# A change to a kernel

A Trainium2 kernel in Tile for eight cores. Each change is traced through the code before it is run; then its result is given, and at the end why.

## The reference

~~~python
import numpy as np
import jax
import jax.numpy as jnp
def _softmax(x, axis=-1):
    return jax.nn.softmax(x, axis=axis)
def _gelu(x):
    return jax.nn.gelu(x, approximate=True)
def _silu(x):
    return jax.nn.silu(x)
def _sigmoid(x):
    return jax.nn.sigmoid(x)
def _layernorm(x, axis=-1, eps=1e-05):
    m = jnp.mean(x, axis=axis, keepdims=True)
    v = jnp.var(x, axis=axis, keepdims=True)
    return (x - m) / jnp.sqrt(v + eps)
def _scatter_add(tgt, idx, src, axis=0):
    return tgt.at[idx].add(src)
def _segment_sum(src, seg, n):
    return jax.ops.segment_sum(src, seg, n)
kernel_name = 'mk_adj_preln_d2_adj_r2_fa68f9'
def setup_float32(seed: int=0):
    np.random.seed(seed)
    _w = jnp.asarray
    def _rec_inputs():
        import jax
        import jax.numpy as jnp
        _gk = jax.random.key(0)
        x = 7.34e-05 + 1 * jax.random.normal(jax.random.fold_in(_gk, 1), (16, 512, 256), jnp.float32)
        _a = jax.random.bernoulli(jax.random.fold_in(_gk, 2), 0.03125, (512, 512))
        _a = jnp.logical_or(_a, jnp.swapaxes(_a, -1, -2))
        _a = jnp.logical_or(_a, jnp.eye(512, dtype=bool))
        _af = _a.astype(jnp.float32)
        adj = _af
        return (x, adj)
    x, adj = _rec_inputs()
    def _L0_gnn_setup():
        import jax, jax.numpy as jnp
        import numpy as np
        B, N, D, H = (16, 1025, 256, 8)
        LN_EPS = 1e-05
        def _make_mask(key, n):
            n_proto = n - 1
            adj = jax.random.bernoulli(key, 0.03, (n_proto, n_proto)).astype(jnp.float32)
            adj = jnp.clip(adj + adj.T + jnp.eye(n_proto, dtype=jnp.float32), 0.0, 1.0)
            mask = jnp.zeros((n, n), dtype=jnp.float32)
            mask = mask.at[0, :].set(1.0).at[:, 0].set(1.0)
            mask = mask.at[1:, 1:].set(adj)
            return mask
        key = jax.random.key(0)
        ks = jax.random.split(key, 7)
        s = 1.0 / np.sqrt(D)
        return {'x': jax.random.normal(ks[0], (B, N, D), dtype=jnp.float32), 'w_qkv': jax.random.uniform(ks[1], (D, 3 * D), dtype=jnp.float32, minval=-s, maxval=s), 'w_proj': jax.random.uniform(ks[2], (D, D), dtype=jnp.float32, minval=-s, maxval=s), 'b_proj': jnp.zeros((D,), dtype=jnp.float32), 'ln_gamma': jnp.ones((D,), dtype=jnp.float32), 'ln_beta': jnp.zeros((D,), dtype=jnp.float32), 'attn_mask': _make_mask(ks[3], N)}
    _L0_gnn_all = _L0_gnn_setup()
    _L0_gnn_in = {k: v for k, v in _L0_gnn_all.items() if k in ('w_qkv', 'w_proj', 'b_proj', 'ln_gamma', 'ln_beta')}
    del _L0_gnn_all
    def _L1_gnn_setup():
        import jax, jax.numpy as jnp
        import numpy as np
        B, N, D, H = (4, 1024, 256, 8)
        HD = D // H
        key = jax.random.key(0)
        ks = jax.random.split(key, 10)
        x = jax.random.normal(ks[0], (B, N, D), dtype=jnp.float32)
        adj = (jax.random.uniform(ks[1], (N, N)) < 0.1).astype(jnp.float32)
        s = 1.0 / np.sqrt(D)
        Wq = jax.random.normal(ks[2], (D, D), dtype=jnp.float32) * s
        Wk = jax.random.normal(ks[3], (D, D), dtype=jnp.float32) * s
        Wv = jax.random.normal(ks[4], (D, D), dtype=jnp.float32) * s
        Wo = jax.random.normal(ks[5], (D, D), dtype=jnp.float32) * s
        bq = jnp.zeros((D,), jnp.float32)
        bk = jnp.zeros((D,), jnp.float32)
        bv = jnp.zeros((D,), jnp.float32)
        bo = jnp.zeros((D,), jnp.float32)
        return {'x': x, 'adj': adj, 'Wq': Wq, 'bq': bq, 'Wk': Wk, 'bk': bk, 'Wv': Wv, 'bv': bv, 'Wo': Wo, 'bo': bo}
    _L1_gnn_all = _L1_gnn_setup()
    _L1_gnn_in = {k: v for k, v in _L1_gnn_all.items() if k in ('Wq', 'bq', 'Wk', 'bk', 'Wv', 'bv', 'Wo', 'bo')}
    del _L1_gnn_all
    return {'x': x, 'adj': adj, 'L0_gnn_w_qkv': _L0_gnn_in['w_qkv'], 'L0_gnn_w_proj': _L0_gnn_in['w_proj'], 'L0_gnn_b_proj': _L0_gnn_in['b_proj'], 'L0_gnn_ln_gamma': _L0_gnn_in['ln_gamma'], 'L0_gnn_ln_beta': _L0_gnn_in['ln_beta'], 'L1_gnn_Wq': _L1_gnn_in['Wq'], 'L1_gnn_bq': _L1_gnn_in['bq'], 'L1_gnn_Wk': _L1_gnn_in['Wk'], 'L1_gnn_bk': _L1_gnn_in['bk'], 'L1_gnn_Wv': _L1_gnn_in['Wv'], 'L1_gnn_bv': _L1_gnn_in['bv'], 'L1_gnn_Wo': _L1_gnn_in['Wo'], 'L1_gnn_bo': _L1_gnn_in['bo']}
def reference_float32(x, adj, L0_gnn_w_qkv, L0_gnn_w_proj, L0_gnn_b_proj, L0_gnn_ln_gamma, L0_gnn_ln_beta, L1_gnn_Wq, L1_gnn_bq, L1_gnn_Wk, L1_gnn_bk, L1_gnn_Wv, L1_gnn_bv, L1_gnn_Wo, L1_gnn_bo):
    import jax
    import jax.numpy as jnp
    def _L0_gnn_ref(x, w_qkv, w_proj, b_proj, ln_gamma, ln_beta, attn_mask):
        import jax, jax.numpy as jnp
        import numpy as np
        B, N, D, H = (16, 1025, 256, 8)
        LN_EPS = 1e-05
        def _make_mask(key, n):
            n_proto = n - 1
            adj = jax.random.bernoulli(key, 0.03, (n_proto, n_proto)).astype(jnp.float32)
            adj = jnp.clip(adj + adj.T + jnp.eye(n_proto, dtype=jnp.float32), 0.0, 1.0)
            mask = jnp.zeros((n, n), dtype=jnp.float32)
            mask = mask.at[0, :].set(1.0).at[:, 0].set(1.0)
            mask = mask.at[1:, 1:].set(adj)
            return mask
        b, n, d = x.shape
        hd = d // H
        scale = hd ** (-0.5)
        qkv = (x @ w_qkv).reshape(b, n, 3, H, hd).transpose(2, 0, 3, 1, 4)
        q, k, v = (qkv[0], qkv[1], qkv[2])
        attn = jnp.einsum('bhnd,bhmd->bhnm', q, k) * scale
        attn = jnp.where(attn_mask[None, None] == 0, -jnp.inf, attn)
        attn = jax.nn.softmax(attn, axis=-1)
        o = jnp.einsum('bhnm,bhmd->bhnd', attn, v).transpose(0, 2, 1, 3).reshape(b, n, d)
        o = o @ w_proj + b_proj
        mu = jnp.mean(o, axis=-1, keepdims=True)
        var = jnp.mean(jnp.square(o - mu), axis=-1, keepdims=True)
        ln = (o - mu) * jax.lax.rsqrt(var + LN_EPS) * ln_gamma + ln_beta
        return o + ln
    def _L1_gnn_ref(x, adj, Wq, bq, Wk, bk, Wv, bv, Wo, bo):
        import jax, jax.numpy as jnp
        import numpy as np
        B, N, D, H = (4, 1024, 256, 8)
        HD = D // H
        b, n, d = x.shape
        q = (x @ Wq + bq).reshape(b, n, H, HD)
        k = (x @ Wk + bk).reshape(b, n, H, HD)
        v = (x @ Wv + bv).reshape(b, n, H, HD)
        scores = jnp.einsum('bqhd,bkhd->bhqk', q, k) / jnp.sqrt(jnp.float32(HD))
        scores = scores + (1.0 - adj)[None, None, :, :] * -1000000000.0
        attn = jax.nn.softmax(scores, axis=-1)
        out = jnp.einsum('bhqk,bkhd->bqhd', attn, v).reshape(b, n, d)
        return out @ Wo + bo
    h = jnp.maximum(_layernorm(x, axis=-1), 0.0)
    x = x + _L0_gnn_ref(h, L0_gnn_w_qkv, L0_gnn_w_proj, L0_gnn_b_proj, L0_gnn_ln_gamma, L0_gnn_ln_beta, adj)
    h = jnp.maximum(_layernorm(x, axis=-1), 0.0)
    x = x + _L1_gnn_ref(h, adj, L1_gnn_Wq, L1_gnn_bq, L1_gnn_Wk, L1_gnn_bk, L1_gnn_Wv, L1_gnn_bv, L1_gnn_Wo, L1_gnn_bo)
    return x
_drawn_inputs = setup_float32
def setup_float32(seed=0):
    import zlib
    import numpy as np
    out = dict(_drawn_inputs(seed))
    spreads = {'L0_gnn_b_proj': (0.0, 0.1),
     'L0_gnn_ln_gamma': (1.0, 0.2),
     'L0_gnn_ln_beta': (0.0, 0.1),
     'L1_gnn_bq': (0.0, 0.8),
     'L1_gnn_bk': (0.0, 0.8),
     'L1_gnn_bv': (0.0, 0.1),
     'L1_gnn_bo': (0.0, 0.1)}
    factors = {'L1_gnn_Wq': 4.149, 'L1_gnn_Wk': 3.932}
    for name, (base, spread) in spreads.items():
        noise = np.random.default_rng([zlib.crc32(name.encode()), seed]).standard_normal(out[name].shape)
        drawn = base * np.exp(spread * noise) if base else spread * noise
        out[name] = jnp.asarray(drawn.astype(out[name].dtype))
    for name, factor in factors.items():
        out[name] = (out[name] * factor).astype(out[name].dtype)
    return out
def setup_inputs():
    return {k: jnp.asarray(v).astype(jnp.bfloat16) for k, v in setup_float32(0).items()}
def reference(**inputs):
    out = reference_float32(**{k: v.astype(jnp.float32) for k, v in inputs.items()})
    return jax.tree.map(lambda v: v.astype(jnp.bfloat16), out)
~~~

## The kernel

This version passes the check below.

~~~python
import concourse.bass as bass
import concourse.tile as tile
from concourse import mybir
F32 = mybir.dt.float32
BF16 = mybir.dt.bfloat16
ALU = mybir.AluOpType
AF = mybir.ActivationFunctionType
SCALE = 32.0 ** -0.5
EPS = 1e-5
def input_shard_spec():
    return {"x": (("core_a", "core_b", "hbm"), None, None)}
def kernel(tc, ins, outs):
    nc = tc.nc
    out = outs[0]
    with (
        tc.sbuf_pool(name="const", bufs=1) as cp,
        tc.sbuf_pool(name="work", bufs=2) as wp,
        tc.psum_pool(name="ps_s", bufs=2) as ps_s,
        tc.psum_pool(name="ps_o", bufs=1) as ps_o,
        tc.psum_pool(name="ps_m", bufs=2) as ps_m,
    ):
        xs = [cp.tile([128, 4, 256], BF16, name=f"x{b}") for b in range(2)]
        nc.sync.dma_start(out=xs[0][:], in_=ins["x"][0].rearrange("(p t) d -> p t d", t=4))
        W = {}
        wqkv = cp.tile([128, 2, 768], BF16, name="wqkv")
        nc.scalar.dma_start(out=wqkv[:], in_=ins["L0_gnn_w_qkv"][:].rearrange("(c p) n -> p c n", p=128))
        adj = cp.tile([128, 4, 512], BF16, name="adj")
        nc.sync.dma_start(out=adj[:], in_=ins["adj"][:].rearrange("(p t) d -> p t d", t=4))
        nc.sync.dma_start(out=xs[1][:], in_=ins["x"][1].rearrange("(p t) d -> p t d", t=4))
        for n in ("L0_gnn_w_proj", "L1_gnn_Wq", "L1_gnn_Wk", "L1_gnn_Wv", "L1_gnn_Wo"):
            W[n] = cp.tile([128, 2, 256], BF16, name="w" + n)
            nc.gpsimd.dma_start(out=W[n][:], in_=ins[n][:].rearrange("(c p) n -> p c n", p=128))
        bc = {}
        for n in ("L0_gnn_b_proj", "L0_gnn_ln_gamma", "L0_gnn_ln_beta", "L1_gnn_bv", "L1_gnn_bo"):
            bc[n] = cp.tile([128, 256], BF16, name="b" + n)
            nc.gpsimd.dma_start(out=bc[n][:], in_=ins[n][:].unsqueeze(0).broadcast_to([128, 256]))
        bcol = {}
        for n in ("L1_gnn_bq", "L1_gnn_bk"):
            raw = cp.tile([128, 2], BF16, name="r" + n)
            nc.gpsimd.dma_start(out=raw[:], in_=ins[n][:].rearrange("(c p) -> p c", p=128), )
            bcol[n] = cp.tile([128, 2], F32, name="c" + n)
            nc.gpsimd.tensor_copy(bcol[n][:], raw[:])
        ident = cp.tile([128, 128], BF16, name="ident")
        nc.gpsimd.memset(ident[:], 0.0)
        nc.gpsimd.affine_select(out=ident[:], in_=ident[:], compare_op=ALU.not_equal, fill=1.0,
                                base=0, pattern=[[-1, 128]], channel_multiplier=1)
        mhalf = cp.tile([128, 4], F32, name="mhalf")
        nc.gpsimd.memset(mhalf[:], -0.5)
        vaug = {}
        for b in range(2):
            vaug[b] = cp.tile([128, 4, 8, 33], BF16, name=f"vaug{b}")
            nc.gpsimd.memset(vaug[b][:, :, :, 32:33], 1.0)
        maskT = cp.tile([128, 4, 512], BF16, name="maskT")
        for kt in range(4):
            mp = ps_m.tile([128, 4, 128], BF16, name="mp", tag="m")
            for t in range(4):
                nc.tensor.transpose(mp[:, t, :], adj[:, t, :].rearrange("p (a k) -> p a k", k=4)[:, :, kt], ident[:])
            nc.vector.tensor_copy(maskT[:, kt, :], mp[:].rearrange("p t a -> p (t a)"))
        def rstd_of(mv, tag):
            ve = wp.tile([128, 4], F32, name="ve" + tag, tag="ve")
            nc.gpsimd.tensor_scalar(ve[:], mv[:, :, 1], EPS, None, ALU.add)
            rstd = wp.tile([128, 4], F32, name="rstd" + tag, tag="rstd")
            nc.gpsimd.tensor_tensor(rstd[:], ve[:], mhalf[:], ALU.pow)
            nmr = wp.tile([128, 4], F32, name="nmr" + tag, tag="nmr")
            nc.vector.scalar_tensor_tensor(nmr[:], mv[:, :, 0], -1.0, rstd[:], ALU.mult, ALU.mult)
            return rstd, nmr
        def stats(src, tag):
            mv = wp.tile([128, 4, 2], F32, name="mv" + tag, tag="mv")
            for t in range(4):
                st = wp.tile([128, 6], F32, name="st", tag="st", bufs=4)
                nc.vector.bn_stats(st[:], src[:, t, :])
                nc.vector.bn_aggr(mv[:, t, :], st[:])
            return mv
        def prologue(l, b, X):
            tag = f"{l}{b}"
            mv = stats(X, tag)
            rstd, nmr = rstd_of(mv, tag)
            h = wp.tile([128, 4, 256], BF16, name="h" + tag, tag="h")
            for t in range(4):
                nc.gpsimd.tensor_scalar(h[:, t, :], X[:, t, :], rstd[:, t:t + 1], nmr[:, t:t + 1], ALU.mult, ALU.add)
            hp = ps_m.tile([128, 2, 512], BF16, name="hp", tag="m")
            for t in range(4):
                for c in range(2):
                    nc.tensor.transpose(hp[:, c, t * 128:(t + 1) * 128], h[:, t, c * 128:(c + 1) * 128], ident[:])
            hT = wp.tile([128, 2, 512], BF16, name="hT" + tag, tag="hT")
            nc.vector.tensor_scalar(hT[:], hp[:], 0.0, None, ALU.max)
            qT = wp.tile([128, 2, 512], BF16, name="qT" + tag, tag="qT")
            kT = wp.tile([128, 2, 512], BF16, name="kT" + tag, tag="kT")
            for g in range(2):
                for dst, nm, off in ((qT, "q", 0), (kT, "k", 256)):
                    pp = ps_m.tile([128, 512], F32, name="pp", tag="m")
                    for c in range(2):
                        if l == 0:
                            w = wqkv[:, c, off + g * 128: off + (g + 1) * 128]
                        else:
                            w = W["L1_gnn_W" + nm][:, c, g * 128:(g + 1) * 128]
                        nc.tensor.matmul(pp[:], w, hT[:, c, :], start=(c == 0), stop=(c == 1))
                    if l == 0:
                        if nm == "q":
                            nc.scalar.activation(dst[:, g, :], pp[:], AF.Identity)
                        else:
                            nc.vector.tensor_copy(dst[:, g, :], pp[:])
                    else:
                        bia = bcol["L1_gnn_b" + nm][:, g:g + 1]
                        if nm == "q":
                            nc.scalar.activation(dst[:, g, :], pp[:], AF.Identity, bias=bia)
                        else:
                            nc.vector.tensor_scalar(dst[:, g, :], pp[:], bia, None, ALU.add)
            va = vaug[b]
            for tp in range(2):
                vp = ps_m.tile([128, 2, 256], F32, name="vp", tag="m")
                for j in range(2):
                    t = tp * 2 + j
                    for c in range(2):
                        w = wqkv[:, c, 512:768] if l == 0 else W["L1_gnn_Wv"][:, c, :]
                        nc.tensor.matmul(vp[:, j, :], hT[:, c, t * 128:(t + 1) * 128], w, start=(c == 0), stop=(c == 1))
                for j in range(2):
                    t = tp * 2 + j
                    dst = va[:, t, :, 0:32]
                    src = vp[:, j, :].rearrange("p (h d) -> p h d", d=32)
                    if l == 0:
                        nc.vector.tensor_copy(dst, src)
                    else:
                        nc.vector.tensor_tensor(dst, src, bc["L1_gnn_bv"][:].rearrange("p (h d) -> p h d", d=32), ALU.add)
            return qT, kT, va
        def attention(l, b, qT, kT, va):
            osb = wp.tile([128, 4, 256], BF16, name=f"osb{l}{b}", tag="osb")
            for g in range(2):
                O = ps_o.tile([128, 4, 256], F32, name="O", tag="O")
                for kt in range(4):
                    P = wp.tile([128, 4, 512], BF16, name="P", tag="P", bufs=4)
                    for hp in range(2):
                        S = ps_s.tile([128, 2, 512], F32, name="S", tag="S")
                        for j in range(2):
                            h = hp * 2 + j
                            nc.tensor.matmul(S[:, j, :], kT[32 * h:32 * h + 32, g, kt * 128:(kt + 1) * 128],
                                             qT[32 * h:32 * h + 32, g, :], start=True, stop=True)
                        nc.scalar.activation(P[:, 2 * hp:2 * hp + 2, :], S[:], AF.Exp, scale=SCALE)
                    eng = nc.vector
                    eng.tensor_tensor(P[:], P[:], maskT[:, kt, :].unsqueeze(1).broadcast_to([128, 4, 512]), ALU.mult)
                    for qt in range(4):
                        for h in range(4):
                            nc.tensor.matmul(O[:, qt, h * 33:(h + 1) * 33], P[:, h, qt * 128:(qt + 1) * 128],
                                             va[:, kt, 4 * g + h, :], start=(kt == 0 and qt % 2 == 0 and h == 0),
                                             stop=(kt == 3), skip_group_check=True)
                rz = wp.tile([128, 4, 4], F32, name="rz", tag="rz")
                Ov = O[:, :, 0:132].rearrange("p q (h d) -> p q h d", d=33)
                nc.vector.reciprocal(rz[:], Ov[:, :, :, 32])
                for qq in range(4):
                    nc.vector.tensor_tensor(osb[:, qq, g * 128:(g + 1) * 128].rearrange("p (h d) -> p h d", d=32),
                                            Ov[:, qq, :, 0:32], rz[:, qq, :].unsqueeze(2).broadcast_to([128, 4, 32]), ALU.mult)
            return osb
        def project(osb, w):
            op = ps_m.tile([128, 2, 512], BF16, name="op", tag="m")
            for t in range(4):
                for c in range(2):
                    nc.tensor.transpose(op[:, c, t * 128:(t + 1) * 128], osb[:, t, c * 128:(c + 1) * 128], ident[:])
            oT = wp.tile([128, 2, 512], BF16, name="oT", tag="oT")
            nc.vector.tensor_copy(oT[:], op[:])
            res = []
            for tp in range(2):
                pr = ps_m.tile([128, 2, 256], F32, name="pr", tag="m")
                for j in range(2):
                    t = tp * 2 + j
                    for c in range(2):
                        nc.tensor.matmul(pr[:, j, :], oT[:, c, t * 128:(t + 1) * 128], w[:, c, :], start=(c == 0), stop=(c == 1))
                yield tp, pr
        xb = {}
        def bcast2(ap):
            return ap.unsqueeze(1).broadcast_to([128, 2, 256])
        def epi0(b, osb):
            o = wp.tile([128, 4, 256], F32, name=f"o{b}", tag="o")
            for tp, pr in project(osb, W["L0_gnn_w_proj"]):
                nc.vector.tensor_tensor(o[:, 2 * tp:2 * tp + 2, :], pr[:], bcast2(bc["L0_gnn_b_proj"][:]), ALU.add)
            mv = stats(o, f"e{b}")
            rstd, nmr = rstd_of(mv, f"e{b}")
            z = wp.tile([128, 4, 256], BF16, name=f"z{b}", tag="z")
            xo = wp.tile([128, 4, 256], F32, name=f"xo{b}", tag="xo")
            x1 = cp.tile([128, 4, 256], F32, name=f"x1_{b}")
            nc.gpsimd.tensor_tensor(xo[:], o[:], xb[b][:], ALU.add)
            for t in range(4):
                nc.gpsimd.tensor_scalar(z[:, t, :], o[:, t, :], rstd[:, t:t + 1], nmr[:, t:t + 1], ALU.mult, ALU.add)
            nc.vector.tensor_tensor(z[:], z[:], bc["L0_gnn_ln_gamma"][:].unsqueeze(1).broadcast_to([128, 4, 256]), ALU.mult)
            nc.vector.tensor_tensor(x1[:], z[:], xo[:], ALU.add)
            return x1
        every = [cp.tile([128, 8, 1024], BF16, name=f"every{b}") for b in range(2)]
        def epi1(b, osb, x1b):
            fin = wp.tile([128, 4, 256], BF16, name=f"fin{b}", tag="fin")
            for tp, pr in project(osb, W["L1_gnn_Wo"]):
                nc.vector.tensor_tensor(fin[:, 2 * tp:2 * tp + 2, :], pr[:], x1b[:, 2 * tp:2 * tp + 2, :], ALU.add)
            return fin
        for b in range(2):
            xb[b] = cp.tile([128, 4, 256], F32, name=f"xb{b}")
            nc.gpsimd.tensor_tensor(xb[b][:], xs[b][:], bc["L0_gnn_ln_beta"][:].unsqueeze(1).broadcast_to([128, 4, 256]), ALU.add)
        q0 = prologue(0, 0, xs[0])
        q1 = prologue(0, 1, xs[1])
        x1, qk = {}, {}
        osb0 = attention(0, 0, *q0)
        x1[0] = epi0(0, osb0)
        qk[0] = prologue(1, 0, x1[0])
        osb1 = attention(0, 1, *q1)
        x1[1] = epi0(1, osb1)
        qk[1] = prologue(1, 1, x1[1])
        fins = []
        for b in range(2):
            x1b = cp.tile([128, 4, 256], F32, name=f"x1b{b}")
            nc.gpsimd.tensor_tensor(x1b[:], x1[b][:], bc["L1_gnn_bo"][:].unsqueeze(1).broadcast_to([128, 4, 256]), ALU.add)
            osb = attention(1, b, *qk[b])
            fin = epi1(b, osb, x1b)
            with tc.collective(replica_groups=[list(range(8))], shared_outs=[every[b][:]], sems=1) as cc:
                (recv,) = cc.sems
                inc = cc.remote_dma_broadcast_einops(every[b][:], fin[:].rearrange("p t d -> p (t d)"), remote_sem=recv, repeat="R p f -> S p R f")
                cc.wait_inc(recv, inc, acquire=[every[b][:]])
            nc.sync.dma_start(out=out[:].rearrange("(r b) (p t) d -> b p r (t d)", b=2, t=4)[b], in_=every[b][:])
~~~

## The check

Each version is built for the chip and then run in the instruction-level simulator with its race detector on. The run must end, and the outputs must be finite and agree with the reference within bounds. A version can fail by a data race, a semaphore race, a deadlock, NaN or inf, wrong values, a read of memory that it has not written, or a refusal by the build. The simulator fills memory that was never written with NaN and refuses most reads of bytes that still belong to an earlier tile. Tile gives a tile its slot at its first write; tiles of one tag take their slots in the order in which the code first writes them, while other ready work may be reordered; a deadlock over slots is found when the kernel is built.

## Change 1, to the kernel above

~~~diff
--- before.py
+++ after.py
@@ -7,8 +7,11 @@
 AF = mybir.ActivationFunctionType
 SCALE = 32.0 ** -0.5
 EPS = 1e-5
+NEG = -1.0e9
 def input_shard_spec():
     return {"x": (("core_a", "core_b", "hbm"), None, None)}
+def mask_on_pe(l, b, hf, g, kp):
+    return kp == 1 and g == 0
 def kernel(tc, ins, outs):
     nc = tc.nc
     out = outs[0]
@@ -16,30 +19,43 @@
         tc.sbuf_pool(name="const", bufs=1) as cp,
         tc.sbuf_pool(name="work", bufs=2) as wp,
         tc.psum_pool(name="ps_s", bufs=2) as ps_s,
-        tc.psum_pool(name="ps_o", bufs=1) as ps_o,
+        tc.psum_pool(name="ps_o", bufs=2) as ps_o,
         tc.psum_pool(name="ps_m", bufs=2) as ps_m,
     ):
         xs = [cp.tile([128, 4, 256], BF16, name=f"x{b}") for b in range(2)]
-        nc.sync.dma_start(out=xs[0][:], in_=ins["x"][0].rearrange("(p t) d -> p t d", t=4))
+        xv = [ins["x"][b].rearrange("(p t) d -> p t d", t=4) for b in range(2)]
+        wqkv = cp.tile([128, 2, 768], BF16, name="wqkv")
+        adj = cp.tile([128, 4, 512], BF16, name="adj")
+        nc.sync.dma_start(out=xs[0][:, 0:2, :], in_=xv[0][:, 0:2, :])
+        nc.scalar.dma_start(out=xs[0][:, 2:4, :], in_=xv[0][:, 2:4, :])
+        nc.sync.dma_start(out=wqkv[:], in_=ins["L0_gnn_w_qkv"][:].rearrange("(c p) n -> p c n", p=128))
+        nc.scalar.dma_start(out=adj[:], in_=ins["adj"][:].rearrange("(p t) d -> p t d", t=4))
+        nc.sync.dma_start(out=xs[1][:], in_=xv[1])
         W = {}
-        wqkv = cp.tile([128, 2, 768], BF16, name="wqkv")
-        nc.scalar.dma_start(out=wqkv[:], in_=ins["L0_gnn_w_qkv"][:].rearrange("(c p) n -> p c n", p=128))
-        adj = cp.tile([128, 4, 512], BF16, name="adj")
-        nc.sync.dma_start(out=adj[:], in_=ins["adj"][:].rearrange("(p t) d -> p t d", t=4))
-        nc.sync.dma_start(out=xs[1][:], in_=ins["x"][1].rearrange("(p t) d -> p t d", t=4))
         for n in ("L0_gnn_w_proj", "L1_gnn_Wq", "L1_gnn_Wk", "L1_gnn_Wv", "L1_gnn_Wo"):
             W[n] = cp.tile([128, 2, 256], BF16, name="w" + n)
-            nc.gpsimd.dma_start(out=W[n][:], in_=ins[n][:].rearrange("(c p) n -> p c n", p=128))
         bc = {}
         for n in ("L0_gnn_b_proj", "L0_gnn_ln_gamma", "L0_gnn_ln_beta", "L1_gnn_bv", "L1_gnn_bo"):
             bc[n] = cp.tile([128, 256], BF16, name="b" + n)
-            nc.gpsimd.dma_start(out=bc[n][:], in_=ins[n][:].unsqueeze(0).broadcast_to([128, 256]))
-        bcol = {}
+        bcol, braw = {}, {}
         for n in ("L1_gnn_bq", "L1_gnn_bk"):
-            raw = cp.tile([128, 2], BF16, name="r" + n)
-            nc.gpsimd.dma_start(out=raw[:], in_=ins[n][:].rearrange("(c p) -> p c", p=128), )
+            braw[n] = cp.tile([128, 2], BF16, name="r" + n)
             bcol[n] = cp.tile([128, 2], F32, name="c" + n)
-            nc.gpsimd.tensor_copy(bcol[n][:], raw[:])
+        def ldw(n):
+            nc.sync.dma_start(out=W[n][:], in_=ins[n][:].rearrange("(c p) n -> p c n", p=128))
+        def ldb(n):
+            nc.sync.dma_start(out=bc[n][:], in_=ins[n][:].unsqueeze(0).broadcast_to([128, 256]))
+        ldb("L0_gnn_ln_beta")
+        ldw("L0_gnn_w_proj")
+        ldb("L0_gnn_b_proj")
+        ldb("L0_gnn_ln_gamma")
+        for n in ("L1_gnn_Wq", "L1_gnn_Wk", "L1_gnn_Wv"):
+            ldw(n)
+        for n in ("L1_gnn_bq", "L1_gnn_bk"):
+            nc.sync.dma_start(out=braw[n][:], in_=ins[n][:].rearrange("(c p) -> p c", p=128))
+        ldb("L1_gnn_bv")
+        ldw("L1_gnn_Wo")
+        ldb("L1_gnn_bo")
         ident = cp.tile([128, 128], BF16, name="ident")
         nc.gpsimd.memset(ident[:], 0.0)
         nc.gpsimd.affine_select(out=ident[:], in_=ident[:], compare_op=ALU.not_equal, fill=1.0,
@@ -50,54 +66,80 @@
         for b in range(2):
             vaug[b] = cp.tile([128, 4, 8, 33], BF16, name=f"vaug{b}")
             nc.gpsimd.memset(vaug[b][:, :, :, 32:33], 1.0)
+        for n in ("L1_gnn_bq", "L1_gnn_bk"):
+            nc.gpsimd.tensor_copy(bcol[n][:], braw[n][:])
         maskT = cp.tile([128, 4, 512], BF16, name="maskT")
-        for kt in range(4):
-            mp = ps_m.tile([128, 4, 128], BF16, name="mp", tag="m")
-            for t in range(4):
-                nc.tensor.transpose(mp[:, t, :], adj[:, t, :].rearrange("p (a k) -> p a k", k=4)[:, :, kt], ident[:])
-            nc.vector.tensor_copy(maskT[:, kt, :], mp[:].rearrange("p t a -> p (t a)"))
-        def rstd_of(mv, tag):
-            ve = wp.tile([128, 4], F32, name="ve" + tag, tag="ve")
-            nc.gpsimd.tensor_scalar(ve[:], mv[:, :, 1], EPS, None, ALU.add)
-            rstd = wp.tile([128, 4], F32, name="rstd" + tag, tag="rstd")
-            nc.gpsimd.tensor_tensor(rstd[:], ve[:], mhalf[:], ALU.pow)
-            nmr = wp.tile([128, 4], F32, name="nmr" + tag, tag="nmr")
+        maskB = cp.tile([128, 4, 512], BF16, name="maskB")
+        def masks():
+            for kt in range(4):
+                mp = ps_m.tile([128, 4, 128], BF16, name="mp", tag="m")
+                for t in range(4):
+                    nc.tensor.transpose(mp[:, t, :], adj[:, t, :].rearrange("p (a k) -> p a k", k=4)[:, :, kt], ident[:])
+                nc.vector.tensor_copy(maskT[:, kt, :], mp[:].rearrange("p t a -> p (t a)"))
+                nc.gpsimd.tensor_scalar(maskB[:, kt, :], maskT[:, kt, :], -NEG, NEG, ALU.mult, ALU.add)
+        def rstd_of(mv, tag, on_pool=True):
+            n = 2
+            ve = wp.tile([128, n], F32, name="ve" + tag, tag="ve")
+            rstd = wp.tile([128, n], F32, name="rstd" + tag, tag="rstd", bufs=3)
+            nc.gpsimd.tensor_scalar(ve[:], mv[:, :, 1], 1.0, EPS, ALU.mult, ALU.add)
+            nc.gpsimd.tensor_tensor(rstd[:], ve[:], mhalf[:, 0:n], ALU.pow)
+            nmr = wp.tile([128, n], F32, name="nmr" + tag, tag="nmr", bufs=3)
             nc.vector.scalar_tensor_tensor(nmr[:], mv[:, :, 0], -1.0, rstd[:], ALU.mult, ALU.mult)
             return rstd, nmr
         def stats(src, tag):
-            mv = wp.tile([128, 4, 2], F32, name="mv" + tag, tag="mv")
-            for t in range(4):
+            mv = wp.tile([128, 2, 2], F32, name="mv" + tag, tag="mv", bufs=3)
+            for t in range(2):
                 st = wp.tile([128, 6], F32, name="st", tag="st", bufs=4)
                 nc.vector.bn_stats(st[:], src[:, t, :])
                 nc.vector.bn_aggr(mv[:, t, :], st[:])
             return mv
-        def prologue(l, b, X):
-            tag = f"{l}{b}"
+        class Pro:
+            pass
+        def pro_half(l, b, X, hf, pr):
+            if hf == 0:
+                pr.hT = wp.tile([128, 2, 512], BF16, name=f"hT{l}{b}", tag="hT")
+            tag = f"{l}{b}{hf}"
             mv = stats(X, tag)
             rstd, nmr = rstd_of(mv, tag)
-            h = wp.tile([128, 4, 256], BF16, name="h" + tag, tag="h")
-            for t in range(4):
-                nc.gpsimd.tensor_scalar(h[:, t, :], X[:, t, :], rstd[:, t:t + 1], nmr[:, t:t + 1], ALU.mult, ALU.add)
-            hp = ps_m.tile([128, 2, 512], BF16, name="hp", tag="m")
-            for t in range(4):
+            h = wp.tile([128, 2, 256], BF16, name="h" + tag, tag="h", bufs=3)
+            eng = nc.vector if (l == 0 and b == 0) else nc.gpsimd
+            for t in range(2):
+                eng.tensor_scalar(h[:, t, :], X[:, t, :], rstd[:, t:t + 1], nmr[:, t:t + 1], ALU.mult, ALU.add)
+            hp = ps_m.tile([128, 2, 256], BF16, name="hp", tag="m")
+            for t in range(2):
                 for c in range(2):
                     nc.tensor.transpose(hp[:, c, t * 128:(t + 1) * 128], h[:, t, c * 128:(c + 1) * 128], ident[:])
-            hT = wp.tile([128, 2, 512], BF16, name="hT" + tag, tag="hT")
-            nc.vector.tensor_scalar(hT[:], hp[:], 0.0, None, ALU.max)
-            qT = wp.tile([128, 2, 512], BF16, name="qT" + tag, tag="qT")
-            kT = wp.tile([128, 2, 512], BF16, name="kT" + tag, tag="kT")
+            nc.vector.tensor_scalar(pr.hT[:, :, hf * 256:(hf + 1) * 256], hp[:], 0.0, None, ALU.max)
+        def pro_v(l, b, hf, pr):
+            va = vaug[b]
+            vp = ps_m.tile([128, 2, 256], F32, name="vp", tag="m")
+            for j in range(2):
+                t = hf * 2 + j
+                for c in range(2):
+                    w = wqkv[:, c, 512:768] if l == 0 else W["L1_gnn_Wv"][:, c, :]
+                    nc.tensor.matmul(vp[:, j, :], pr.hT[:, c, t * 128:(t + 1) * 128], w, start=(c == 0), stop=(c == 1))
+            dst = va[:, 2 * hf:2 * hf + 2, :, 0:32]
+            src = vp[:].rearrange("p t (h d) -> p t h d", d=32)
+            if l == 0:
+                nc.vector.tensor_copy(dst, src)
+            else:
+                bv = bc["L1_gnn_bv"][:].rearrange("p (h d) -> p h d", d=32).unsqueeze(1).broadcast_to([128, 2, 8, 32])
+                nc.vector.tensor_tensor(dst, src, bv, ALU.add)
+        def pro_qk(l, b, pr):
+            pr.qT = wp.tile([128, 2, 512], BF16, name=f"qT{l}{b}", tag="qT")
+            pr.kT = wp.tile([128, 2, 512], BF16, name=f"kT{l}{b}", tag="kT")
             for g in range(2):
-                for dst, nm, off in ((qT, "q", 0), (kT, "k", 256)):
+                for dst, nm, off in ((pr.qT, "q", 0), (pr.kT, "k", 256)):
                     pp = ps_m.tile([128, 512], F32, name="pp", tag="m")
                     for c in range(2):
                         if l == 0:
                             w = wqkv[:, c, off + g * 128: off + (g + 1) * 128]
                         else:
                             w = W["L1_gnn_W" + nm][:, c, g * 128:(g + 1) * 128]
-                        nc.tensor.matmul(pp[:], w, hT[:, c, :], start=(c == 0), stop=(c == 1))
+                        nc.tensor.matmul(pp[:], w, pr.hT[:, c, :], start=(c == 0), stop=(c == 1))
                     if l == 0:
                         if nm == "q":
-                            nc.scalar.activation(dst[:, g, :], pp[:], AF.Identity)
+                            nc.scalar.copy(dst[:, g, :], pp[:])
                         else:
                             nc.vector.tensor_copy(dst[:, g, :], pp[:])
                     else:
@@ -106,109 +148,120 @@
                             nc.scalar.activation(dst[:, g, :], pp[:], AF.Identity, bias=bia)
                         else:
                             nc.vector.tensor_scalar(dst[:, g, :], pp[:], bia, None, ALU.add)
+        def attn_half(l, b, hf, pr):
             va = vaug[b]
-            for tp in range(2):
-                vp = ps_m.tile([128, 2, 256], F32, name="vp", tag="m")
-                for j in range(2):
-                    t = tp * 2 + j
-                    for c in range(2):
-                        w = wqkv[:, c, 512:768] if l == 0 else W["L1_gnn_Wv"][:, c, :]
-                        nc.tensor.matmul(vp[:, j, :], hT[:, c, t * 128:(t + 1) * 128], w, start=(c == 0), stop=(c == 1))
-                for j in range(2):
-                    t = tp * 2 + j
-                    dst = va[:, t, :, 0:32]
-                    src = vp[:, j, :].rearrange("p (h d) -> p h d", d=32)
-                    if l == 0:
-                        nc.vector.tensor_copy(dst, src)
-                    else:
-                        nc.vector.tensor_tensor(dst, src, bc["L1_gnn_bv"][:].rearrange("p (h d) -> p h d", d=32), ALU.add)
-            return qT, kT, va
-        def attention(l, b, qT, kT, va):
-            osb = wp.tile([128, 4, 256], BF16, name=f"osb{l}{b}", tag="osb")
+            oT = wp.tile([128, 2, 256], BF16, name=f"oT{l}{b}{hf}", tag="oT")
+            q0 = hf * 256
             for g in range(2):
-                O = ps_o.tile([128, 4, 256], F32, name="O", tag="O")
-                for kt in range(4):
-                    P = wp.tile([128, 4, 512], BF16, name="P", tag="P", bufs=4)
+                O = ps_o.tile([128, 2, 256], F32, name="O", tag="O")
+                for kp in range(2):
+                    pe_mask = mask_on_pe(l, b, hf, g, kp)
+                    P = wp.tile([128, 4, 2, 256], BF16, name="P", tag="P", bufs=6)
+                    mk = maskT[:, 2 * kp:2 * kp + 2, q0:q0 + 256]
                     for hp in range(2):
-                        S = ps_s.tile([128, 2, 512], F32, name="S", tag="S")
-                        for j in range(2):
-                            h = hp * 2 + j
-                            nc.tensor.matmul(S[:, j, :], kT[32 * h:32 * h + 32, g, kt * 128:(kt + 1) * 128],
-                                             qT[32 * h:32 * h + 32, g, :], start=True, stop=True)
-                        nc.scalar.activation(P[:, 2 * hp:2 * hp + 2, :], S[:], AF.Exp, scale=SCALE)
-                    eng = nc.vector
-                    eng.tensor_tensor(P[:], P[:], maskT[:, kt, :].unsqueeze(1).broadcast_to([128, 4, 512]), ALU.mult)
-                    for qt in range(4):
+                        S = ps_s.tile([128, 2, 2, 256], F32, name="S", tag="S")
+                        if pe_mask:
+                            for j in range(2):
+                                nc.tensor.matmul(S[:, j, :, :], ident[:], maskB[:, 2 * kp:2 * kp + 2, q0:q0 + 256],
+                                                 start=True, stop=False, skip_group_check=True)
+                        for k2 in range(2):
+                            kt = kp * 2 + k2
+                            for j in range(2):
+                                h = hp * 2 + j
+                                nc.tensor.matmul(S[:, j, k2, :], pr.kT[32 * h:32 * h + 32, g, kt * 128:(kt + 1) * 128],
+                                                 pr.qT[32 * h:32 * h + 32, g, q0:q0 + 256],
+                                                 start=(not pe_mask and k2 == 0), stop=True, skip_group_check=True)
+                        nc.scalar.activation(P[:, 2 * hp:2 * hp + 2, :, :], S[:], AF.Exp, scale=SCALE)
+                    if not pe_mask:
+                        nc.vector.tensor_tensor(P[:, 0:3], P[:, 0:3], mk.unsqueeze(1).broadcast_to([128, 3, 2, 256]), ALU.mult)
+                        nc.gpsimd.tensor_tensor(P[:, 3], P[:, 3], mk, ALU.mult)
+                    for k2 in range(2):
+                        kt = kp * 2 + k2
                         for h in range(4):
-                            nc.tensor.matmul(O[:, qt, h * 33:(h + 1) * 33], P[:, h, qt * 128:(qt + 1) * 128],
-                                             va[:, kt, 4 * g + h, :], start=(kt == 0 and qt % 2 == 0 and h == 0),
-                                             stop=(kt == 3), skip_group_check=True)
-                rz = wp.tile([128, 4, 4], F32, name="rz", tag="rz")
+                            for j in range(2):
+                                nc.tensor.matmul(O[:, j, h * 33:(h + 1) * 33], P[:, h, k2, j * 128:(j + 1) * 128],
+                                                 va[:, kt, 4 * g + h, :],
+                                                 start=(kp == 0 and k2 == 0 and j == 0 and h == 0),
+                                                 stop=(kp == 1 and k2 == 1), skip_group_check=True)
+                rz = wp.tile([128, 2, 4], F32, name="rz", tag="rz")
                 Ov = O[:, :, 0:132].rearrange("p q (h d) -> p q h d", d=33)
                 nc.vector.reciprocal(rz[:], Ov[:, :, :, 32])
-                for qq in range(4):
-                    nc.vector.tensor_tensor(osb[:, qq, g * 128:(g + 1) * 128].rearrange("p (h d) -> p h d", d=32),
-                                            Ov[:, qq, :, 0:32], rz[:, qq, :].unsqueeze(2).broadcast_to([128, 4, 32]), ALU.mult)
-            return osb
-        def project(osb, w):
-            op = ps_m.tile([128, 2, 512], BF16, name="op", tag="m")
-            for t in range(4):
+                osb = wp.tile([128, 2, 128], BF16, name="osb", tag="osb")
+                nc.vector.tensor_tensor(osb[:].rearrange("p q (h d) -> p q h d", d=32), Ov[:, :, :, 0:32],
+                                        rz[:].unsqueeze(3).broadcast_to([128, 2, 4, 32]), ALU.mult)
+                op = ps_m.tile([128, 256], BF16, name="op", tag="m")
+                for j in range(2):
+                    nc.tensor.transpose(op[:, j * 128:(j + 1) * 128], osb[:, j, :], ident[:])
+                nc.vector.tensor_copy(oT[:, g, :], op[:])
+            return oT
+        def project(oT, w):
+            pr = ps_m.tile([128, 2, 256], F32, name="pr", tag="m")
+            for j in range(2):
                 for c in range(2):
-                    nc.tensor.transpose(op[:, c, t * 128:(t + 1) * 128], osb[:, t, c * 128:(c + 1) * 128], ident[:])
-            oT = wp.tile([128, 2, 512], BF16, name="oT", tag="oT")
-            nc.vector.tensor_copy(oT[:], op[:])
-            res = []
-            for tp in range(2):
-                pr = ps_m.tile([128, 2, 256], F32, name="pr", tag="m")
-                for j in range(2):
-                    t = tp * 2 + j
-                    for c in range(2):
-                        nc.tensor.matmul(pr[:, j, :], oT[:, c, t * 128:(t + 1) * 128], w[:, c, :], start=(c == 0), stop=(c == 1))
-                yield tp, pr
-        xb = {}
-        def bcast2(ap):
-            return ap.unsqueeze(1).broadcast_to([128, 2, 256])
-        def epi0(b, osb):
-            o = wp.tile([128, 4, 256], F32, name=f"o{b}", tag="o")
-            for tp, pr in project(osb, W["L0_gnn_w_proj"]):
-                nc.vector.tensor_tensor(o[:, 2 * tp:2 * tp + 2, :], pr[:], bcast2(bc["L0_gnn_b_proj"][:]), ALU.add)
-            mv = stats(o, f"e{b}")
-            rstd, nmr = rstd_of(mv, f"e{b}")
-            z = wp.tile([128, 4, 256], BF16, name=f"z{b}", tag="z")
-            xo = wp.tile([128, 4, 256], F32, name=f"xo{b}", tag="xo")
-            x1 = cp.tile([128, 4, 256], F32, name=f"x1_{b}")
-            nc.gpsimd.tensor_tensor(xo[:], o[:], xb[b][:], ALU.add)
-            for t in range(4):
+                    nc.tensor.matmul(pr[:, j, :], oT[:, c, j * 128:(j + 1) * 128], w[:, c, :], start=(c == 0), stop=(c == 1))
+            return pr
+        def b2(t):
+            return t[:].unsqueeze(1).broadcast_to([128, 2, 256])
+        xb, x1, x1b = {}, {}, {}
+        def epi0(b, hf, oT):
+            t0 = 2 * hf
+            pr = project(oT, W["L0_gnn_w_proj"])
+            o = wp.tile([128, 2, 256], F32, name=f"o{b}{hf}", tag="o")
+            nc.vector.tensor_tensor(o[:], pr[:], b2(bc["L0_gnn_b_proj"]), ALU.add)
+            mv = stats(o, f"e{b}{hf}")
+            rstd, nmr = rstd_of(mv, f"e{b}{hf}")
+            z = wp.tile([128, 2, 256], BF16, name=f"z{b}{hf}", tag="z")
+            xo = wp.tile([128, 2, 256], F32, name=f"xo{b}{hf}", tag="xo")
+            X1 = cp.tile([128, 2, 256], F32, name=f"x1_{b}{hf}")
+            nc.gpsimd.tensor_tensor(xo[:], o[:], xb[b][:, t0:t0 + 2, :], ALU.add)
+            for t in range(2):
                 nc.gpsimd.tensor_scalar(z[:, t, :], o[:, t, :], rstd[:, t:t + 1], nmr[:, t:t + 1], ALU.mult, ALU.add)
-            nc.vector.tensor_tensor(z[:], z[:], bc["L0_gnn_ln_gamma"][:].unsqueeze(1).broadcast_to([128, 4, 256]), ALU.mult)
-            nc.vector.tensor_tensor(x1[:], z[:], xo[:], ALU.add)
-            return x1
-        every = [cp.tile([128, 8, 1024], BF16, name=f"every{b}") for b in range(2)]
-        def epi1(b, osb, x1b):
-            fin = wp.tile([128, 4, 256], BF16, name=f"fin{b}", tag="fin")
-            for tp, pr in project(osb, W["L1_gnn_Wo"]):
-                nc.vector.tensor_tensor(fin[:, 2 * tp:2 * tp + 2, :], pr[:], x1b[:, 2 * tp:2 * tp + 2, :], ALU.add)
-            return fin
-        for b in range(2):
+            nc.vector.tensor_tensor(z[:], z[:], b2(bc["L0_gnn_ln_gamma"]), ALU.mult)
+            nc.vector.tensor_tensor(X1[:], z[:], xo[:], ALU.add)
+            return X1
+        every = {(b, hf): cp.tile([128, 8, 512], BF16, name=f"every{b}{hf}") for b in range(2) for hf in range(2)}
+        outv = out[:].rearrange("(r b) (p t) d -> b p r (t d)", b=2, t=4)
+        def epi1(b, hf, oT):
+            pr = project(oT, W["L1_gnn_Wo"])
+            fin = wp.tile([128, 2, 256], BF16, name=f"fin{b}{hf}", tag="fin")
+            nc.vector.tensor_tensor(fin[:], pr[:], x1b[b, hf][:], ALU.add)
+            ev = every[b, hf]
+            with tc.collective(replica_groups=[list(range(8))], shared_outs=[ev[:]], sems=1) as cc:
+                (recv,) = cc.sems
+                inc = cc.remote_dma_broadcast_einops(ev[:], fin[:].rearrange("p t d -> p (t d)"), remote_sem=recv, repeat="R p f -> S p R f")
+                cc.wait_inc(recv, inc, acquire=[ev[:]])
+            nc.sync.dma_start(out=outv[b][:, :, hf * 512:(hf + 1) * 512], in_=ev[:])
+        def make_xb(b):
             xb[b] = cp.tile([128, 4, 256], F32, name=f"xb{b}")
             nc.gpsimd.tensor_tensor(xb[b][:], xs[b][:], bc["L0_gnn_ln_beta"][:].unsqueeze(1).broadcast_to([128, 4, 256]), ALU.add)
-        q0 = prologue(0, 0, xs[0])
-        q1 = prologue(0, 1, xs[1])
-        x1, qk = {}, {}
-        osb0 = attention(0, 0, *q0)
-        x1[0] = epi0(0, osb0)
-        qk[0] = prologue(1, 0, x1[0])
-        osb1 = attention(0, 1, *q1)
-        x1[1] = epi0(1, osb1)
-        qk[1] = prologue(1, 1, x1[1])
-        fins = []
+        def make_x1b(b, hf):
+            x1b[b, hf] = cp.tile([128, 2, 256], F32, name=f"x1b{b}{hf}")
+            nc.gpsimd.tensor_tensor(x1b[b, hf][:], x1[b, hf][:], b2(bc["L1_gnn_bo"]), ALU.add)
+        pros = {(l, b): Pro() for l in range(2) for b in range(2)}
+        def pro0(b):
+            for hf in range(2):
+                pro_half(0, b, xs[b][:, 2 * hf:2 * hf + 2, :], hf, pros[0, b])
+            pro_qk(0, b, pros[0, b])
+            for hf in range(2):
+                pro_v(0, b, hf, pros[0, b])
+        def layer0(b):
+            for hf in range(2):
+                oT = attn_half(0, b, hf, pros[0, b])
+                x1[b, hf] = epi0(b, hf, oT)
+                pro_half(1, b, x1[b, hf], hf, pros[1, b])
+                pro_v(1, b, hf, pros[1, b])
+            pro_qk(1, b, pros[1, b])
+        pro0(0)
+        masks()
+        make_xb(0)
+        make_xb(1)
+        pro0(1)
+        layer0(0)
+        layer0(1)
         for b in range(2):
-            x1b = cp.tile([128, 4, 256], F32, name=f"x1b{b}")
-            nc.gpsimd.tensor_tensor(x1b[:], x1[b][:], bc["L1_gnn_bo"][:].unsqueeze(1).broadcast_to([128, 4, 256]), ALU.add)
-            osb = attention(1, b, *qk[b])
-            fin = epi1(b, osb, x1b)
-            with tc.collective(replica_groups=[list(range(8))], shared_outs=[every[b][:]], sems=1) as cc:
-                (recv,) = cc.sems
-                inc = cc.remote_dma_broadcast_einops(every[b][:], fin[:].rearrange("p t d -> p (t d)"), remote_sem=recv, repeat="R p f -> S p R f")
-                cc.wait_inc(recv, inc, acquire=[every[b][:]])
-            nc.sync.dma_start(out=out[:].rearrange("(r b) (p t) d -> b p r (t d)", b=2, t=4)[b], in_=every[b][:])
+            for hf in range(2):
+                make_x1b(b, hf)
+        for b in range(2):
+            for hf in range(2):
+                oT = attn_half(1, b, hf, pros[1, b])
+                epi1(b, hf, oT)
~~~

### Trace

1. The diff, hunk by hunk.
 - Header: adds `NEG` and `mask_on_pe`, which is true for `kp == 1 and g == 0`.
 - Pools: `ps_o` goes to `bufs=2`.
 - Loads: `xs[0]` is split over two queues; weights and biases move to `nc.sync`; `raw` becomes `braw[n]`.
 - Masks: `maskB` is new, and `masks()` is now a function.
 - Norms: `rstd_of` and `stats` work on two token tiles; `mv`, `rstd`, `nmr` get `bufs=3`.
 - Prologue: split into `pro_half`, `pro_v` and `pro_qk`; V still goes to `vaug[b]`.
 - Attention: `attn_half` handles 256 queries; S, P, O, `osb`, `op`, `oT` are reshaped.
 - Epilogues: per half, four `every` tiles, four collectives.
 - Driver: `layer0(b)` interleaves layer 0 attention halves with layer 1 prologue pieces.

2. PSUM space. S is [128,2,2,256] F32, 4096 B, 2 banks, times 2 slots is 4. O is [128,2,256] F32, 2048 B, 1 bank, times 2 is 2. Tag "m" has at most 2048 B, times 2 is 2. The total is 8, the number of banks the Trainium skill's PSUM page gives. It fits.

3. SBUF. The largest entries are `every` at 4 × 8192 = 32768 B and P at 6 × 4096 = 24576 B. The rest is tiles of 4 KiB or less, so the total stays far below 208 KiB.

4. Loads. Does every reader have its bytes? `xs[0][:, 0:2, :]` and `xs[0][:, 2:4, :]` cover all four t. Each name in `W` and `bc` gets one `ldw` or `ldb`: five and five. `braw` is loaded before `tensor_copy(bcol[n][:], braw[n][:])`. These are BF16 to BF16 copies, so no cast falls on the sync queue. All are covered.

5. Masks. `maskB` = maskT × 1e9 − 1e9, which is 0 or −1e9, exact at 1 because both constants are equal. Its operands are in SBUF, so GpSimd may run it. `masks()` comes before the first attention. After scaling, exp of about −1.8e8 gives 0, not NaN.

6. S without the PE mask. For j = 0, k2 = 0 has `start` true and writes columns 0..255 of bank 0, clearing the bank's bits. k2 = 1 has `start` false and writes 256..511, where bits are clear, so it overwrites. j = 1 does likewise in bank 1.

7. S with the PE mask. The identity matmul writes all 512 columns of bank j with `start=True`; then k2 = 0 and k2 = 1 add to them. Bank j sees just one 32-row head tile, h = 2·hp + j, plus the full-array identity matmul. Do two different 32-row tiles meet in one bank? No: j selects both the head and the bank.

8. O. The first matmul is kp = 0, k2 = 0, h = 0, j = 0, with `start`. The next, j = 1 at column 256, finds clear bits and overwrites. h = 3, j = 1 ends at column 256 + 132 = 388. For kt = 1..3 bits are set and the sums accumulate. The reciprocal reads column 32 of each head, which the ones column of `va` fills. The arithmetic holds, provided `va` contains the right layer's V.

9. P. For g = 0, kp = 0, Vector multiplies heads 0..2 and GpSimd head 3; together they cover P. For kp = 1, g = 0, P needs no multiply. Every element that O's matmuls read has been written and masked.

10. Slots. qT first writes are (0,0), (0,1), (1,0), (1,1) over two slots. The third comes after `attn_half(0,0,1)`, the last reader of the first. hT10 and hT11 take the slots of hT00 and hT01, whose last readers are layer 0's `pro_v` calls. `h`, `o`, `z`, `xo`, `oT` are all consumed before their slot returns. No cycle over slots appears.

11. Who owns `vaug[b]`, and when? `pro_v` has `va = vaug[b]` and writes `va[:, 2 * hf:2 * hf + 2, :, 0:32]` for either l; `attn_half` also takes `va = vaug[b]`. The key holds no layer. By hand, for `layer0(0)`:
 - `pro0(0)` has filled t = 0..3 with layer 0 V.
 - hf = 0: `attn_half(0,0,0)` reads kt = 0..3, all layer 0. Correct.
 - Then `epi0`, `pro_half(1,0,...)` and `pro_v(1, 0, 0, pros[1, 0])`, which writes `va[:, 0:2, :, 0:32]` with layer 1 V from `W["L1_gnn_Wv"]` plus `L1_gnn_bv`.
 - hf = 1: `attn_half(0,0,1)` reads `va[:, kt, 4 * g + h, :]` for kt = 0..3. Tiles 0 and 1 are now layer 1 V; tiles 2 and 3 are still layer 0.
 
12. Could ordering save that read? Tile tracks dependences in code order: `pro_v(1,0,0)` waits for hf = 0's reads, and hf = 1's matmuls wait for that write. The wrong bytes are therefore read in an ordered way, with no race, on every schedule. In the removed driver `attention(0, 0, *q0)` read all queries before `prologue(1, 0, x1[0])` overwrote V, so this hazard came with the half split.

13. Size. The queries in t = 2, 3 of both batches mix about half their keys' V from another layer. The projection and layer norm of epi0 turn that into unit-scale differences in `z`, added to x1; layer 1 then uses x1 in its keys and values for every query. The numbers are finite, since the ones column is untouched and the denominator is right.

14. Output. `outv[b][:, :, hf * 512:(hf + 1) * 512]` selects t = 2hf and 2hf + 1, matching `ev` [128,8,512]. `fin` has two slots for four halves; its reuse depends on the completion of the send, whose bookkeeping is not printed. Nothing printed shows a fault there.

15. Weighing. Space, accumulation flags, mask values and slots show no fault. The overwrite of `vaug[b]` between the two layer 0 halves is certain on every schedule and is ordered, so neither race nor unwritten read should be reported. The forecast is finite output that disagrees with the reference.

Verdict before the run: it gives wrong values (chance of passing: 3 in 100).

### Result

The version gave wrong values.

~~~text
AssertionError: relative error 5.607828e-01 > 2e-2
assert 0.5607827516817129 < 0.02
~~~

## Trying a fix

Step 11 found it: `pro_v(1, 0, 0, ...)` overwrites `vaug[0]` tiles 0 and 1 before `attn_half(0, 0, 1, ...)` reads them, likewise for batch 1. Hence relative error 5.607828e-01 against 2e-2. Each layer needs its own V tile; this keeps the interleaved halves.

~~~diff
--- before.py
+++ after.py
@@ -64,7 +64,8 @@
         nc.gpsimd.memset(mhalf[:], -0.5)
         vaug = {}
-        for b in range(2):
-            vaug[b] = cp.tile([128, 4, 8, 33], BF16, name=f"vaug{b}")
-            nc.gpsimd.memset(vaug[b][:, :, :, 32:33], 1.0)
+        for l in range(2):
+            for b in range(2):
+                vaug[l, b] = cp.tile([128, 4, 8, 33], BF16, name=f"vaug{l}{b}")
+                nc.gpsimd.memset(vaug[l, b][:, :, :, 32:33], 1.0)
         for n in ("L1_gnn_bq", "L1_gnn_bk"):
             nc.gpsimd.tensor_copy(bcol[n][:], braw[n][:])
@@ -112,5 +113,5 @@
             nc.vector.tensor_scalar(pr.hT[:, :, hf * 256:(hf + 1) * 256], hp[:], 0.0, None, ALU.max)
         def pro_v(l, b, hf, pr):
-            va = vaug[b]
+            va = vaug[l, b]
             vp = ps_m.tile([128, 2, 256], F32, name="vp", tag="m")
             for j in range(2):
@@ -150,5 +151,5 @@
                             nc.vector.tensor_scalar(dst[:, g, :], pp[:], bia, None, ALU.add)
         def attn_half(l, b, hf, pr):
-            va = vaug[b]
+            va = vaug[l, b]
             oT = wp.tile([128, 2, 256], BF16, name=f"oT{l}{b}{hf}", tag="oT")
             q0 = hf * 256
~~~

With the layer in the key, both layer 0 halves read layer 0 V and layer 1 reads its own, with all four ones columns set. Two more tiles of 2112 B per partition fit easily, and no PSUM slot changes. The remaining risk is a fault that the value error hid, such as the reuse of `fin` by the third and fourth collectives or the masked S sums. Neither shows a fault in the printed code, so a pass is expected. Chance of passing: 88 in 100.

The patched version passed the check.

The run confirms the cure under this check; the patched version was not run on a chip. Each layer now owns its V tiles, so the rewrite no longer reaches data still to be read. No order is added, and the interleaved halves stay. It gives up 2 × 2112 = 4224 B of SBUF per partition. The reuse of `fin` and the masked S sums, named as risks in the forecast, raised no error. The printed code shows no other buffer to mend.

## Why change 1 failed

The rule comes from the code: a value still to be read must not be overwritten, even where the write is ordered and no race exists. In the original kernel `attention(0, 0, *q0)` took all queries before `prologue(1, 0, x1[0])` rewrote the same buffer, so a key by batch was enough. A chip following the same dependences would compute the same wrong values (not run).

The trace in hindsight. The forecast was right. Step 11 decided it, by running `layer0(0)` by hand, and step 12 excluded a race; both hold. Step 14's doubt about `fin` reuse rested on unprinted send bookkeeping; the patched version keeps those lines and passed, which settles it for this check only. Step 13 gave no number for the error, and its expectation of a large, finite difference agrees with the run.

To carry over. When a loop is split so that the next layer's producer runs between two halves of the current layer's consumer, check that every buffer they share by name is keyed by layer or fully read before the rewrite.
